# A change to a kernel

A Trainium2 kernel in raw Bass. Each change is traced through the code before it is run; then its result is given, and at the end why.

## The inputs

The reference program's inputs, by name, type and shape:

~~~text
x: float32 [32, 256, 128]
adj: float32 [32, 256, 256]
L0_gnn_w_se: float32 [3, 128]
L0_gnn_b_se: float32 [3]
L0_gnn_conv1_w: float32 [128, 128, 1]
L0_gnn_bn1_g: float32 [128]
L0_gnn_bn1_b: float32 [128]
L0_gnn_bn1_m: float32 [128]
L0_gnn_bn1_v: float32 [128]
L0_gnn_conv2_w: float32 [128, 128, 17]
L0_gnn_bn2_g: float32 [128]
L0_gnn_bn2_b: float32 [128]
L0_gnn_bn2_m: float32 [128]
L0_gnn_bn2_v: float32 [128]
L0_gnn_w_msg: float32 [128, 128]
L0_gnn_b_msg: float32 [128]
L0_gnn_w_ih: float32 [384, 256]
L0_gnn_b_ih: float32 [384]
L0_gnn_w_hh: float32 [384, 128]
L0_gnn_b_hh: float32 [384]
~~~

## The kernel

This version passes the check below. Parts that the changes do not touch are left out, as marked.

~~~python
from contextlib import ExitStack
import numpy as np
import concourse.bass as bass
from concourse import mybir
ALU = mybir.AluOpType
ACT = mybir.ActivationFunctionType
F32 = mybir.dt.float32
F32R = mybir.dt.float32r
P = 128
B = 32
N = 256
TAPS = 17
# ... lines 13 to 16 left out
C = GB * N
# ... lines 18 to 20 left out
JP = PAD // PH
CH = 512
NC = C // CH
MB = N // P
NB = CH // P
TG = TAPS // 4
SL = GB * J
QS = SL // NC
RUN = QS - 4 * JP
KIND = 16
# ... lines 31 to 38 stand in the diff
PRODUCTS = [
    (H3, S0123, True), (D2, S02, True), (D3, S13, False),
    (E1, S01, True), (F0, 0, True), (E3, S23, False),
    (F1, 1, False), (F2, 2, False), (F3, 3, False),
]
NP = len(PRODUCTS)
# ... lines 45 to 57 left out
def build(nc, xt_d, xn_d, adj_d, first_d, wsm_d, wcv_d, idn_d, bmsg_d, out_d):
    with ExitStack() as ctx:
        def sb(name, shape, dt=F32):
            return ctx.enter_context(nc.sbuf_tensor(name, shape, dt))
        def sem(name):
            return ctx.enter_context(nc.semaphore(name))
        x = sb("x", [P, C])
        xr = sb("xr", [P, 4, CH])
        xs, r = xr[:, 0:2, :], xr[:, 2:4, :]
        x_hi, x_lo = sb("x_hi", [P, C], F32R), sb("x_lo", [P, C], F32R)
# ... lines 68 to 74 stand in the diff
        cw_hi = sb("cw_hi", [P, TAPS + NSUM * TG, P], F32R)
        cw_lo = sb("cw_lo", [P, TAPS + NSUM * TG, P], F32R)
        w_hl = sb("w_hl", [P, 2, NW, P], F32R)
        w_hi, w_lo = w_hl[:, 0], w_hl[:, 1]
        first = sb("first", [P, P + MW + NPAR])
        w_first, wm, cst = first[:, 0:P], first[:, P:P + MW], first[:, P + MW:]
        idn = sb("idn", [P, P])
        vec = sb("vec", [P, NVEC])
        bias_rows = sb("bias_rows", [P, MW])
        idn4 = bias_rows[:, 0:P]
        S = sb("S", [P, Q, MB, 4, 4])
        sq3, sq, sqn = sb("sq3", [P, MB * 4, 3]), sb("sq", [P, MB * 4, 1]), sb("sqn", [P, MB * 4, 1])
# ... lines 87 to 96 stand in the diff
        mv = first[:, 96:P].rearrange("p (n s) -> p n s", s=2)
        rstd = mv[:, :, 1]
        shift = mv[:, :, 0].rearrange("p (n s) -> p n s", s=NB)
# ... lines 100 to 105 stand in the diff
        taps = xn
        tapsum = [x[:, i * CH:(i + 1) * CH].rearrange("p (g o) -> p g o", g=TG) for i in range(4)]
# ... lines 108 to 110 left out
        bmsg = z[0:2, 1, P:P + MW]
        w_hhr = z[:, 1, CH - P:CH]
        bank = [ctx.enter_context(nc.psum_tensor(f"bank{i}", [P, CH], F32)) for i in range(8)]
        conv1_bank = bank[0]
        msg_bank = [bank[1], bank[7]]
        lr_bank = [bank[6], bank[5]]
        turn_bank = [bank[6], bank[6], bank[6], bank[1]]
        turn_final_bank = [bank[0], bank[0], bank[1], bank[7]]
        r_bank, z_bank, in_bank, hn_bank = bank[2], bank[3], bank[4], bank[5]
        dist_bank = bank[2:6]
        z_final_bank = [bank[3], bank[2]]
        nmp_bank = bank[1]
        shared_bank, side_bank = bank[6], [bank[7], bank[0]]
# ... lines 124 to 144 left out
        nmp_done, mhi_ready, m_ready = sem("nmp_done"), sem("mhi_ready"), sem("m_ready")
        d_ready, vahi_ready, va_ready = sem("d_ready"), sem("vahi_ready"), sem("va_ready")
        h3hi_ready, h3_ready = sem("h3hi_ready"), sem("h3_ready")
        bn1_ready, idn_loaded, hhr_ready = sem("bn1_ready"), sem("idn_loaded"), sem("hhr_ready")
        elow_ready, ehigh_ready = sem("elow_ready"), sem("ehigh_ready")
# ... lines 150 to 156 stand in the diff
        bias_spread, bias_kept, bias_set = sem("bias_spread"), sem("bias_kept"), sem("bias_set")
        e_ready, ef_ready, vbhi_ready, vb_ready = sem("e_ready"), sem("ef_ready"), sem("vbhi_ready"), sem("vb_ready")
        slot_diff, slot_hi, slot_lo = sem("slot_diff"), sem("slot_hi"), sem("slot_lo")
        conv2_done, copy_ready, p_ready = sem("conv2_done"), sem("copy_ready"), sem("p_ready")
# ... lines 161 to 170 left out
        def chunk(t, k):
            return t[:, k * CH:(k + 1) * CH]
        def nodes(t, b, mb):
            return t[:, b * N + mb * P:b * N + (mb + 1) * P]
        def both_blocks(bank):
            return bank[:, 0:MB * MW].rearrange("p (m c) -> p m c", m=MB)
        def part(t, s, k):
            return t[:, s, k * QS:(k + 1) * QS]
        def early(t, s, n, k):
            return t[:, k * CH + s * QS:k * CH + (s + n) * QS].rearrange("p (s m) -> p s m", s=n)
        def late(t, s, k):
            return t[:, s - F0, k * QS:(k + 1) * QS]
# ... lines 183 to 194 stand in the diff
            return t.rearrange("p (h m b) -> p m h b", h=2, b=2)
# ... lines 196 to 202 stand in the diff
            return H[:, c, :].rearrange("p (k m) -> p k m", k=NC)[:, :, 2 * JP:2 * JP + RUN]
        def grid(t):
            return t.rearrange("p (k m) -> p k m", k=NC)
        def odd_e(k):
            return EF[:, k % 2, 0:4, :].rearrange("p (a two) (m h b) -> p a two m h b", two=2, h=2, b=2)[:, :, 1]
        def odd_nodes(k):
            return odd_e(k)[:, :, :, 1]
        def halved(k):
            return EF[:, k % 2, 0:4, :].rearrange("p (a two) j -> p a two j", two=2)[:, :, 0, :]
        def f32(ap):
            return ap.bitcast(F32)
        @block.sync
        def _(sp):
            def load_x(g, k):
                sp.dma_start(chunk(x, k), xt_d[g, :, k * CH:(k + 1) * CH]).then_inc(x_loaded[k], 16)
            def load_xs(g, k):
                sp.dma_start(xs[:, k % 2], xt_d[g, :, k * CH:(k + 1) * CH]).then_inc(xs_loaded[k % 2], 16)
# ... lines 220 to 222 left out
            def load_adj(g, pair):
                sp.dma_start(adj[:, pair % 2], adj_d[g, pair]).then_inc(adj_loaded[pair % 2], 16)
# ... lines 225 to 228 left out
            def store_last(g):
                def rows(a, b):
                    return out_d[g, :, a:b, :], xn[:, a:b, :]
                sp.wait_ge(out_ready, 4 * g + 1)
                sp.dma_start(*rows(0, NB)).then_inc(out_stored[0], 16)
                for k in (1, 2):
                    sp.wait_ge(act_out_ready, k)
                    sp.dma_start(*rows(NB * k, NB * k + NB)).then_inc(out_stored[k], 16)
                k = NC - 1
                sp.wait_ge(out_ready, 4 * g + 2)
                sp.dma_start(*rows(NB * k, NB * k + 2)).then_inc(out_stored[k], 16)
                sp.wait_ge(out_ready, 4 * g + 3)
                sp.dma_start(*rows(NB * k + 2, NB * k + NB)).then_inc(out_stored[k], 16)
            def load_adj_late(g, pair):
                sp.wait_ge(a_ready, 8 * g + 2 * pair - 2)
# ... lines 244 to 298 left out
        def _(pe):
            def mm(out, lhs, rhs, start=False, stop=False):
                return nc.tensor.matmul(out, lhs, rhs, start=start, stop=stop, skip_group_check=True)
            def three(out, w_h, w_l, v_h, v_l, start, stop):
                mm(out, w_h, v_h, start=start)
                mm(out, w_h, v_l)
                return mm(out, w_l, v_h, stop=stop)
# ... lines 306 to 314 left out
            def spread(bank, cols, start):
                rows = bmsg_r[:, :].rearrange("p (o d) -> p o d", o=1).broadcast_to([P, cols // MW, MW])
                return mm(bank[:, 0:cols].rearrange("p (m c) -> p m c", c=MW), ones_r[:, :], rows, start=start)
            def messages(g, b, first=False):
# ... lines 319 to 324 left out
                bank, k = msg_first_bank[b] if first else msg_bank[b % 2], b // 2
# ... lines 326 to 329 left out
                for mb in range(MB):
                    own = src.rearrange("p (n b) -> p b n", b=2)[:, b % 2, mb * P:(mb + 1) * P]
                    last = mm(out[:, mb], own, wm[:, :], stop=(mb == MB - 1))
                last.then_inc(msg_done, 1)
            def keep_bias():
                pe.wait_ge(msg_ready, 5)
                spread(msg_first_bank[4], MW, True).then_inc(bias_spread, 1)
# ... lines 337 to 346 left out
            def distances(g, q, first=False):
# ... lines 348 to 353 left out
                for mb in range(MB):
                    for i in range(4):
                        rows = slice(32 * i, 32 * i + KIND)
# ... lines 357 to 360 left out
            def gather(g, b, first):
                pair = b // 2
# ... lines 363 to 368 left out
                elif b % 2 == 0:
                    pe.wait_ge(m_ready, 4 * g + pair)
                for mb in range(MB):
                    last = mm(nmp_bank[:, :].rearrange("p (n b) -> p b n", b=2)[:, b % 2], msg[:, b, mb, :],
# ... lines 373 to 382 stand in the diff
                for wh, wl, s in taps:
                    at = HQ * (i >= NTE) + 2 * s
                    vh, vl = (t[:, i, :, at:at + RUN // 2] for t in (T_hi, T_lo))
                    last = three(bank, wh, wl, vh, vl, s == 0, False)
                last.then_inc(third_done, 1)
            def halves(n, extra, bank):
                slot, f = PRODUCTS[n][0:2]
                i = THIRD[slot]
                out = bank[:, :].rearrange("p (x h b) -> p h x b", h=2, b=2)
                for t in range(TG + extra):
                    w = TAPS - 1 if t == TG else (4 * t + f if f < 4 else TAPS + TG * (f - 4) + t)
                    m = t // 2
                    at = (2 * (t % 2) if i >= NTE else 1 + t % 2) * HQ + 2 * m
                    vh, vl = (v[:, i, :, at:at + RUN // 2].rearrange("p k (m b) -> p k m b", b=2) for v in (T_hi, T_lo))
                    last = three(out[:, t % 2].rearrange("p (k m) b -> p k m b", k=NC), cw_hi[:, w, :], cw_lo[:, w, :],
                                 vh, vl, False, t == TG + extra - 1)
                last.then_inc(conv2_done, 1)
            def conv2(g, n, first):
                slot, f, extra = PRODUCTS[n]
                if n == 0:
                    pe.wait_ge(h3_ready, 4 * g + 4)
                elif n == 1:
# ... lines 405 to 407 left out
                elif n == 3:
                    pe.wait_ge(vb_ready, 4 * g)
                if first:
                    pe.wait_ge(cw_ready, n + 1)
# ... lines 412 to 428 stand in the diff
                elif n in SIDES:
                    out = side_bank[SIDES.index(n)]
                else:
                    out = side_bank[PHASES.index(n) % 2]
                for t in range(TG + extra):
                    w = 4 * t if t == TG else (4 * t + f if f < 4 else TAPS + TG * (f - 4) + t)
                    if slot in THIRD:
                        vh, vl = (v[:, THIRD[slot], :, 2 * t:2 * t + RUN] for v in (T_hi, T_lo))
                    else:
                        vh, vl = (whole(v, slot, QS)[:, :, 2 * t:2 * t + RUN]
                                  for v in ((ec_hi, ec_lo) if slot < NE else (V_hi, V_lo)))
                    last = three(out[:, :], cw_hi[:, w, :], cw_lo[:, w, :], vh, vl, n in SHARED and t == 0,
                                 t == TG + extra - 1)
                last.then_inc(conv2_done, 1)
# ... lines 443 to 467 left out
            def mix_stage(g, first):
                for n in (0, 1, 3, 2, 4, 5, 6, 7, 8) if first else range(NP):
# ... lines 470 to 472 left out
                    elif n == 0:
# ... lines 474 to 478 left out
                    elif n == 2:
                        pe.wait_ge(exp_ready, 8 * g + 4)
                        pe.wait_ge(vb_ready, 4 * g)
                        third(g, 0)
# ... lines 483 to 488 stand in the diff
                        if n == 4:
                            pe.wait_ge(pre_ready, 2 * g)
                            distances(g, 1)
                        gather(g, n - 2, first)
# ... lines 493 to 503 stand in the diff
                if k >= 1:
                    pe.wait_ge(r_ready, 4 * g + k)
                part(r_bank, HHR, xk, start=True)
                if k >= 1:
                    pe.wait_ge(hn_ready, 4 * g + k)
                part(hn_bank, HHN, xk, start=True, stop=True)
                if k >= 1:
                    pe.wait_ge(z_ready, 4 * g + k)
                part(z_bank, HHZ, xk, start=True).then_inc(gx_done, 1)
# ... lines 513 to 518 left out
                if k >= 1:
                    part(r_bank, ICR, ck, stop=True).then_inc(rhn_done, 1)
# ... lines 521 to 530 left out
                if k == 0:
                    pe.wait_ge(c_ready, 4 * g + 4)
                    part(r_bank, ICR, ck, stop=True).then_inc(rhn_done, 1)
                part(in_bank, ICN, ck, stop=True).then_inc(in_done, 1)
                if k == 0 and not last:
                    conv1(g + 1, k)
                part(z_bank, ICZ, ck, stop=True).then_inc(z_done, 1)
            def turn(g, k, last):
# ... lines 539 to 541 left out
                elif k in (1, 2):
                    pe.wait_ge(y_ready, 4 * g + k)
                elif k == NC - 1 and not last:
                    pe.wait_ge(msg_ready, 8 * g + 15)
                for j in range(NB):
                    turned = nc.tensor.transpose(turn_bank[k][:, j * P:(j + 1) * P],
                                                 r[:, k % 2, j * P:(j + 1) * P], idn[:, :])
# ... lines 549 to 555 stand in the diff
                part(r_bank, HHR, xk, start=True)
                part(r_bank, IMR, mk)
                pe.wait_ge(hn_ready, 4 * g + k)
                part(hn_bank, HHN, xk, start=True, stop=True)
                part(r_bank, ICR, ck, stop=True).then_inc(rhn_done, 1)
                turn(g, k - 1, True)
                pe.wait_ge(narg_ready, 4 * g + k)
                part(in_bank, IMN, mk, start=True)
                part(in_bank, ICN, ck, stop=True).then_inc(in_done, 1)
                pe.wait_ge(z_ready, 4 * g + k)
                pe.wait_ge(r_ready, 4 * g + k + 1)
# ... lines 567 to 573 stand in the diff
                k = NC - 1
                pe.wait_ge(idn4_ready, 1)
# ... lines 576 to 598 left out
            def warm(out, n, blocks):
                rows = ones_r[:, :].rearrange("p (o d) -> p o d", o=1).broadcast_to([P, blocks, P])
# ... lines 601 to 621 left out
        def _(act):
            def v(c):
                return vec[:, c:c + 1]
            def split_x(g, k, first):
# ... lines 626 to 632 left out
                nc.scalar.activation(chunk(x_hi, k), src, ACT.Copy).then_inc(xhi_ready, 1)
            def relu1(g, k, first=False):
                act.wait_ge(conv1_done, 4 * g + k + 1)
                src = (conv1_first_bank[k] if first else conv1_bank)[:, :].rearrange("p (c m) -> p c m", c=PH)
                dst = H[:, :, k * QS + 2 * JP:k * QS + 2 * JP + RUN]
                nc.scalar.activation(dst, src, ACT.Relu, bias=v(SH1), scale=v(SC1)).then_inc(h_ready, 1)
            def message(g, b, first=False):
# ... lines 640 to 642 left out
                nc.scalar.activation(S[:, b // 4, :, b % 4, :], out[:, :, P:MW], ACT.Copy).then_inc(msg_ready, 1)
            def set_bias(g, b):
# ... lines 645 to 648 left out
                rows = bias_rows[:, :].rearrange("p (o d) -> p o d", o=1).broadcast_to([P, MB, MW])
                nc.scalar.activation(both_blocks(msg_bank[b % 2]), rows, ACT.Copy).then_inc(bias_set, 1)
            def keep_bias():
                act.wait_ge(bias_spread, 1)
                nc.scalar.activation(bias_rows[:, :], msg_first_bank[4][:, 0:MW], ACT.Copy).then_inc(bias_kept, 1)
            def operands(g, q, first=False):
# ... lines 655 to 658 left out
                nc.scalar.activation(LR[:, :, :], src[:, :].rearrange("p (i n) -> p i n", i=2),
                                     ACT.Copy).then_inc(lr_ready, 1)
            def weights(g, b):
                act.wait_ge(dist_done, 8 * g + b + 1)
                if b >= 4:
                    act.wait_ge(nmp_done, 8 * g + b - 3)
# ... lines 665 to 673 stand in the diff
            def d_hi(g, k):
                act.wait_ge(d_ready, 4 * g + k + 1)
                nc.scalar.activation(early(ec_hi, D2, 2, k), EF[:, k % 2, 8:10, :],
                                     ACT.Copy).then_inc(vahi_ready, 1)
            def slot_high(slot, src, done, n):
                act.wait_ge(done, n)
                dst = T_hi[:, THIRD[slot], :, 0:QS] if slot in THIRD else whole(V_hi, slot, QS)
# ... lines 681 to 696 stand in the diff
                if j == 0 and side == 0 and not first:
                    act.wait_ge(msg_ready, 8 * g + 8)
                elif j == 1:
                    act.wait_ge(p_ready, 2 * g + side + 1)
                elif j == 2:
# ... lines 702 to 709 stand in the diff
            def half(g, side, first):
                act.wait_ge(conv2_done, NP * g + (4 if first and side == 1 else SIDES[side] + 1))
                nc.scalar.activation(P1[:, side, :], side_bank[side][:, :], ACT.Identity, bias=v(SH2),
                                     scale=v(SC2)).then_inc(p_ready, 1)
            def relu2(g, c):
                act.wait_ge(t_ready, 4 * g + c + 1)
                nc.scalar.activation(phase(c_hi, c), inner(c), ACT.Relu).then_inc(chi_ready, 1)
# ... lines 717 to 722 left out
            def mix_stage(g, first):
                if first:
                    slot_high(E1, E_all[:, 1], elow_ready, 1)
                    act.wait_ge(hhr_loaded, 16)
                    nc.scalar.activation(w_hi[:, 1, :], w_hhr, ACT.Copy).then_inc(whi_ready, 1)
# ... lines 728 to 734 left out
                    nc.scalar.activation(tw_hi[:, 0:2 * NTE, :], tapsum3, ACT.Copy).then_inc(twhi_ready, 1)
# ... lines 736 to 760 left out
                    shared(g, 2, 1)
# ... lines 762 to 771 left out
                    return
                shared(g, 0, 0)
# ... lines 774 to 790 stand in the diff
                normalise_rows(g - 1, 0)
                normalise_rows(g - 1, 1)
# ... lines 793 to 814 left out
            def gru_stage(g, last):
                for k in range(NC):
# ... lines 817 to 848 left out
                    if final:
                        for h in range(2):
                            half = slice(h * N, (h + 1) * N)
# ... lines 852 to 856 left out
            act.dma_start(xr[:, 0], xt_d[0, :, 0:CH]).then_inc(xs_loaded[0], 16)
            rest = xr[:, 1:4, :].rearrange("p k n -> p (k n)")
            act.dma_start(rest, xt_d[0, :, CH:]).then_inc(xs_loaded[1], 16)
            act.wait_ge(first_loaded, 16)
            nc.scalar.activation(w_hi[:, 0, :], w_first, ACT.Copy).then_inc(whi_ready, 1)
            sums = cw_hi[:, TAPS:, :].rearrange("p (s g) o -> p s g o", g=TG)
            def sum_hi(s):
                nc.scalar.activation(sums[:, s], tapsum[s], ACT.Copy, scale=-1.0 if s == 2 else 1.0).then_inc(cwhi_ready, 1)
            def tap_hi(f):
                dst, src = (t[:, 0:TAPS - 1, :].rearrange("p (g k) o -> p g k o", k=4)[:, :, f] for t in (cw_hi, taps))
# ... lines 867 to 874 stand in the diff
                nc.scalar.activation(w_hi[:, NF:, :], w_rest.rearrange("p (a b) -> p a b", b=P),
                                     ACT.Copy).then_inc(whi_ready, 1)
# ... lines 877 to 885 left out
            nc.scalar.activation(cw_hi[:, TAPS - 1:TAPS, :], last_tap, ACT.Copy).then_inc(cwhi_ready, 1)
# ... lines 887 to 912 left out
        def _(pool):
            def rsqrt(dst, src, eps, n):
                shape = [P, dst.shape[1]]
                nc.gpsimd.tensor_tensor(dst, src, eps.broadcast_to(shape), ALU.add).then_inc(eps_added, 1)
                pool.wait_ge(eps_added, n)
                return nc.gpsimd.tensor_tensor(dst, dst, pconst[:, 2:3].broadcast_to(shape), ALU.pow)
            def pair(t, c):
                return t[:, c:c + 2]
            steps = [0]
            def step(dst, a, b, op):
                nc.gpsimd.tensor_tensor(dst, a, b, op).then_inc(pool_step, 1)
# ... lines 924 to 929 left out
            rsqrt(pair(vec, ISD1), pair(cst, V1), pconst[:, 0:1], 1).then_inc(eps_added, 1)
            pool.wait_ge(eps_added, 2)
            step(pair(vec, SC1), pair(vec, ISD1), pair(cst, G1), ALU.mult)
            step(pair(vec, TM1), pair(vec, SC1), pair(cst, M1), ALU.mult)
            nc.gpsimd.tensor_tensor(pair(vec, SH1), pair(cst, B1), pair(vec, TM1), ALU.subtract).then_inc(bn1_ready, 1)
            pool.wait_ge(bn1_ready, 1)
            half_c = pconst[:, 3:4]
            step(pair(vec, TM1), pair(cst, BIR), pair(cst, BHR), ALU.add)
            step(pair(vec, BR), pair(vec, TM1), half_c.broadcast_to([P, 2]), ALU.mult)
            nc.gpsimd.tensor_tensor(vec[:, BH:BH + 1], cst[:, BHN:BHN + 1], half_c, ALU.mult).then_inc(vec_ready, 1)
            def chunk_rstd(g, k):
                pool.wait_ge(mv_ready, 4 * g + k + 1)
                rsqrt(rstd[:, NB * k:NB * k + NB], mv[:, NB * k:NB * k + NB, 1], pconst[:, 1:2],
# ... lines 943 to 955 stand in the diff
                for k in range(NC):
# ... lines 957 to 962 left out
            for h in range(2):
                pool.wait_ge(eps_ready, h + 1)
                at = NB * (NC - 1) + 2 * h
                last = rstd[:, at:at + 2]
                nc.gpsimd.tensor_tensor(last, last, pconst[:, 2:3].broadcast_to([P, 2]), ALU.pow).then_inc(rstd_ready, 1)
        @block.vector
        def _(dve):
# ... lines 970 to 979 left out
            def setup_small():
                rows = H[:, :, :].rearrange("p c (k m) -> p (c k) m", k=NC)
                nc.vector.memset(f32(ones_r[:, :]), 0.0).then_inc(warm_ready, 1)
                dve.wait_ge(warm_ready, 1)
                nc.vector.memset(f32(ones_r[0:2, :]), 1.0).then_inc(warm_ready, 1)
                nc.vector.memset(rows[:, :, 0:2 * JP], 0.0)
                nc.vector.memset(rows[:, :, 2 * JP + RUN:QS], 0.0).then_inc(warm_ready, 1)
# ... lines 987 to 991 left out
                TT(w_lo[:, 0, :], w_first, f32(w_hi[:, 0, :]), ALU.subtract).then_inc(small_ready, 1)
            def setup_messages():
# ... lines 994 to 996 left out
                STT(bmsg_r[0:2, :], f32(bmsg_r[0:2, :]), con(KNM, 2), bmsg, ALU.mult,
                    ALU.add).then_inc(small_ready, 1)
# ... lines 999 to 1004 left out
            def setup_hhr_lo():
                dve.wait_ge(whi_ready, 2)
                TT(w_lo[:, 1, :], w_hhr, f32(w_hi[:, 1, :]), ALU.subtract).then_inc(hhr_ready, 1)
# ... lines 1008 to 1015 left out
            def setup_third():
                dst = tapsum3.rearrange("p (i s) o -> p i s o", i=NTE)
# ... lines 1018 to 1021 left out
            def setup_third_lo():
                dve.wait_ge(twhi_ready, 1)
                TT(tw_lo[:, 0:2 * NTE, :], tapsum3, f32(tw_hi[:, 0:2 * NTE, :]), ALU.subtract).then_inc(tw_ready, 1)
# ... lines 1025 to 1028 left out
            def setup_tap_lo(f, n):
                dve.wait_ge(cwhi_ready, n)
                dst, src, hi = (t[:, 0:TAPS - 1, :].rearrange("p (g k) o -> p g k o", k=4)[:, :, f]
                                for t in (cw_lo, taps, cw_hi))
                return STT(dst, src, -1.0 if f % 2 else 1.0, f32(hi), ALU.mult, ALU.subtract)
            def split_x(g, k, first):
                dve.wait_ge(xhi_ready, 4 * g + k + 1)
                src = chunk(x, k) if first else xs[:, k % 2]
                TT(chunk(x_lo, k), src, f32(chunk(x_hi, k)), ALU.subtract).then_inc(x_ready, 1)
            def shifted(a, n, q):
                flat = H[:, :, :].rearrange("p a b -> p (a b)")
                at = a * SL + q * QS + 2
                return flat[:, at:at + n * SL].rearrange("p (a b) -> p a b", a=n)[:, :, 0:QS]
            def early_differences(g, k):
                dve.wait_ge(h_ready, 4 * g + k + 1)
                TT(EF[:, k % 2, 8, :], part(H, 2, k), part(H, 3, k), ALU.subtract)
                TT(EF[:, k % 2, 9, :], part(H, 3, k), shifted(0, 1, k)[:, 0], ALU.subtract).then_inc(d_ready, 1)
# ... lines 1046 to 1054 left out
            def slots_e_high():
                flat = H[:, :, :].rearrange("p a b -> p (a b)")
# ... lines 1057 to 1065 left out
            def slot_low(slot, src, n):
                dve.wait_ge(slot_hi, n)
                dst, hi = ((t[:, THIRD[slot], :, 0:QS] for t in (T_lo, T_hi)) if slot in THIRD
                           else (whole(t, slot, QS) for t in (V_lo, V_hi)))
                TT(dst, src.rearrange("p (k m) -> p k m", k=NC), f32(hi), ALU.subtract).then_inc(slot_lo, 1)
            def late_differences_e(g, k):
                cols = slice(k * QS, (k + 1) * QS)
                TT(EF[:, k % 2, 0:2, :], H[:, 0:2, cols], H[:, 2:4, cols], ALU.subtract)
                TT(EF[:, k % 2, 2:4, :], H[:, 2:4, cols], shifted(0, 2, k), ALU.subtract).then_inc(e_ready, 1)
            def late_differences_f(g, k):
                dve.wait_ge(e_ready, 4 * g + k - 3)
                first_e = EF[:, k % 2, :, :].rearrange("p a b -> p (a b)")[:, 2:QS + 2]
# ... lines 1078 to 1086 stand in the diff
                TT(out[:, :, 0], even, odd, ALU.subtract)
                TT(out[:, :, 1, 0:HQ // 2 - 1], even[:, :, 1:], odd[:, :, 0:HQ // 2 - 1], ALU.subtract).then_inc(ef_ready, 1)
                dve.wait_ge(odd_step, 4 * g + k - 3)
                TT(ahead, ahead, behind, ALU.subtract).then_inc(third_ready, 1)
# ... lines 1091 to 1105 stand in the diff
                dve.wait_ge(t_ready, 4 * g + side + 1)
                out, own = (b[:, :].rearrange("p (x h b) -> p x h b", h=2, b=2) for b in (side_bank[side], shared_bank))
                odd = hn[:, 0, side * (CH // 2):(side + 1) * (CH // 2)].rearrange("p (x o b) -> p x o b", o=1, b=2)
                TT(out, own, odd.broadcast_to([P, CH // 4, 2, 2]), ALU.add).then_inc(copy_ready, 1)
            def rows(g, q, first=False):
                dve.wait_ge(msg_ready, 8 * g + 4 * q + 4)
                if not first or q == 1:
                    dve.wait_ge(lr_done, 2 * g + q)
                s = S[:, q].rearrange("p m b c -> p (m b) c")[:, :, 0:3]
                s2 = s.rearrange("p e (o c) -> p e o c", o=1).broadcast_to([P, MB * 4, 2, 3])
                left, right = (U[:, i].rearrange("p m b k -> p (m b) k") for i in range(2))
                hi, lo = (left[:, :, c:c + 6].rearrange("p e (o c) -> p e o c", o=2) for c in (0, 6))
                twice = right[:, :, 0:12].rearrange("p e (o h c) -> p e o h c", o=2, h=2)
                at = 6 * g + 3 * q
                nc.vector.tensor_copy(hi, s2)
                TT(sq3[:, :, :], s, s, ALU.mult).then_inc(rows_step, 1)
                dve.wait_ge(rows_step, at + 1)
                TT(lo, s2, f32(hi), ALU.subtract)
                TS(twice[:, :, :, 0, :], f32(hi), 2.0, None, ALU.mult)
                TT(sq[:, :, :], sq3[:, :, 0:1], sq3[:, :, 1:2], ALU.add).then_inc(rows_step, 1)
                dve.wait_ge(rows_step, at + 2)
                TS(twice[:, :, :, 1, :], f32(lo), 2.0, None, ALU.mult)
                for dst in (sqn[:, :, :], left[:, :, SQH:SQH + 1], right[:, :, SQH + 2:SQH + 3]):
                    last = STT(dst, sq[:, :, :], -1.0, sq3[:, :, 2:3], ALU.mult, ALU.subtract)
                last.then_inc(rows_step, 1)
                dve.wait_ge(rows_step, at + 3)
                TT(left[:, :, SQL:SQL + 1], sqn[:, :, :], f32(left[:, :, SQH:SQH + 1]), ALU.subtract)
                TT(right[:, :, SQL + 2:SQL + 3], sqn[:, :, :], f32(right[:, :, SQH + 2:SQH + 3]),
                   ALU.subtract).then_inc(rows_ready, 1)
            def mask(g, b):
                if b % 2 == 0:
                    dve.wait_ge(adj_loaded[b // 2 % 2], 32 * g + 16 * (b // 4) + 16)
                dve.wait_ge(exp_ready, 8 * g + b + 1)
                TT(A[b % 4], A[b % 4], adj[:, b // 2 % 2, b % 2].rearrange("p m n -> p (m n)"),
# ... lines 1140 to 1146 stand in the diff
                TT(inner(c), grid(P1[:, c % 2, :]), phase(x[:, :], c), ALU.add).then_inc(t_step, 1)
            def conv_sum(g, c, first):
                dve.wait_ge(conv2_done, NP * g + PHASES[c] + 1)
                dve.wait_ge(t_step, 4 * g + 4)
                STT(inner(c), grid(side_bank[c % 2][:, :]), v(SC2 if c < 2 else NSC2), inner(c), ALU.mult,
                    ALU.add).then_inc(t_ready, 1)
            def conv_lo(g, c):
                dve.wait_ge(chi_ready, 4 * g + c + 1)
                STT(phase(c_lo, c), inner(c), 0.0, f32(phase(c_hi, c)), ALU.max, ALU.subtract).then_inc(c_ready, 1)
            def node_rows(k):
                return xn[:, NB * k:NB * k + NB, :]
            def residual(g, k):
                dve.wait_ge(turn_done, 4 * g + k + 1)
                dve.wait_ge(xn_loaded[k], 16 * g + 16)
                STT(node_rows(k), node_rows(k), 4.0, turn_bank[k][:, :].rearrange("p (a d) -> p a d", a=NB), ALU.mult,
                    ALU.add).then_inc(y_ready, 1)
# ... lines 1163 to 1177 left out
            def norm_shift(g, k):
                at = slice(NB * k, NB * k + NB)
                dve.wait_ge(rstd_ready, 4 * g + k + 1)
                STT(mv[:, at, 0], mv[:, at, 0], -1.0, rstd[:, at], ALU.mult, ALU.mult).then_inc(shift_ready, 1)
            def final_chunk(g):
# ... lines 1183 to 1187 left out
                STT(hk, rk, 1.0, hk, ALU.add, ALU.mult).then_inc(gated_ready, 1)
                dve.wait_ge(gated_ready, 4 * g + k + 1)
                dve.wait_ge(in_done, 4 * g + k + 1)
                TT(hk, hk, in_bank[:, :], ALU.add).then_inc(narg_ready, 1)
# ... lines 1192 to 1194 left out
                TT(rk, chunk(x, k), hk, ALU.subtract).then_inc(diff_ready, 1)
# ... lines 1196 to 1198 left out
                for h in range(2):
                    half = slice(h * N, (h + 1) * N)
                    dve.wait_ge(z_ready, 4 * g + k + 1 + h)
                    STT(rk[:, half], zk[:, half], -1.0, rk[:, half], ALU.add, ALU.mult).then_inc(f_ready, 1)
                for h in range(2):
                    rows = range(NB * k + 2 * h, NB * k + 2 * h + 2)
# ... lines 1205 to 1213 left out
                    at = slice(rows[0], rows[0] + 2)
                    TS(rstd[:, at], mv[:, at, 1], 4.0 * EPS, None, ALU.add).then_inc(eps_ready, 1)
# ... lines 1216 to 1224 left out
            def mix_stage(g, prev):
# ... lines 1226 to 1228 left out
                def stats_done(k):
                    norm(lambda: dve.wait_ge(stats_ready, 4 * prev + k + 1))
# ... lines 1231 to 1291 left out
                late_differences(2)
                late_differences(3)
# ... lines 1294 to 1309 stand in the diff
                base(g, 2, first)
                norm_stats(prev, 3)
                stats_done(3)
# ... lines 1313 to 1316 left out
                norm_shift(prev, 0)
                norm_shift(prev, 1)
# ... lines 1319 to 1326 stand in the diff
                mask(g, 6)
                sums_lo(g, 1)
                add_third(g, 0)
                conv_lo(g, 0)
                mask(g, 7)
# ... lines 1332 to 1340 left out
            def gru_stage(g, last):
                for k in range(NC):
# ... lines 1343 to 1345 left out
                    rk, zk, hk = r[:, k % 2, :], z[:, k % 2, :], hn[:, k % 2, :]
                    if last and k == 2:
# ... lines 1348 to 1353 stand in the diff
                    if not last and k in (1, 2):
                        late_lo(g + 1, k - 1)
                    if not last and k == NC - 1:
                        early_differences(g + 1, k)
                        h3_lo(g + 1, k)
# ... lines 1359 to 1366 stand in the diff
                        early_differences(g + 1, k)
                        h3_lo(g + 1, k)
                    dve.wait_ge(n_ready, 4 * g + k + 1)
                    TT(rk, chunk(x, k), hk, ALU.subtract).then_inc(diff_ready, 1)
# ... lines 1371 to 1374 left out
                    STT(rk, zk, -1.0, rk, ALU.add, ALU.mult).then_inc(f_ready, 1)
# ... lines 1376 to 1394 left out
            TT(tapsum[4], tapsum[0], tapsum[3], ALU.add).then_inc(tapsum_ready, 1)
# ... lines 1396 to 1423 left out
    return negate, np.eye(P, dtype=np.float32)
# ... lines 1425 to 1460 left out
~~~

## The check

Each version is built for the chip and then run in the instruction-level simulator with its race detector on. The run must end, and the outputs must be finite and agree with the reference within bounds. A version can fail by a data race, a semaphore race, a deadlock, NaN or inf, wrong values, a read of memory that it has not written, or a refusal by the build. The simulator fills memory that was never written with NaN and refuses most reads of bytes that still belong to an earlier tile. The race detector takes semaphore waits and drains, with what follows from them, as order. Queue order serves between TensorE's matmuls and transposes, except in the row-tile case below; on another engine it does not order a compute instruction's write after an earlier compute instruction's read, whatever the distance. It also counts as data races, when nothing orders them, two engines on one PSUM bank and 32-partition quadrant, reads included; two matmuls from different row tiles of one tiling mode into one bank and quadrant; and two Pool instructions in which different Q7 cores both read or both write the same 16 partitions, the cores being counted from each operand's start partition. A wait on an engine's compute instruction covers its earlier compute instructions. Most reads of SBUF or PSUM bytes last written under another tensor's name are refused, padding included.

## Change 1, to the kernel above

~~~diff
--- before.py
+++ after.py
@@ -31,8 +31,9 @@
 Q = GB // 4
 MW = P + 4
 D2, D3, H3, F0, F1, F2, F3, E1, E3 = range(9)
-NE, NV, NT, NTE = 3, 2, 4, 2
-THIRD = {7: 0, 8: 1, 5: 2, 6: 3}
+NE, NV, NT, NTE = 3, 1, 5, 2
+THIRD = {7: 0, 8: 1, 3: 2, 5: 3, 6: 4}
+PAIRS = ((2, 0), (3, 2), (4, 3))
 HQ = QS // 2
 S01, S02, S13, S23, S0123 = range(4, 9)
 NSUM = 5
@@ -68,7 +69,7 @@
         xn = sb("xn", [P, C // P, P])
         adj = sb("adj", [P, 2, 2, MB, N])
         H = sb("H", [P, PH, SL])
-        EF = sb("EF", [P, 2, 11, QS])
+        EF = sb("EF", [P, 2, 12, QS])
         V_hi, V_lo = sb("V_hi", [P, NV, SL], F32R), sb("V_lo", [P, NV, SL], F32R)
         T_hi, T_lo = sb("T_hi", [P, NT, NC, 3 * HQ], F32R), sb("T_lo", [P, NT, NC, 3 * HQ], F32R)
         tw_hi, tw_lo = sb("tw_hi", [P, NT * 2, P], F32R), sb("tw_lo", [P, NT * 2, P], F32R)
@@ -87,10 +88,9 @@
         U = sb("U", [P, 2, MB, 4, 32], F32R)
         LR = sb("LR", [P, 2, N], F32R)
         msg = sb("msg", [P, GB, MB, P])
-        m_hi, m_lo = sb("m_hi", [P, 2 * CH], F32R), sb("m_lo", [P, 2 * CH], F32R)
         ec_hi, ec_lo = sb("ec_hi", [P, C + CH], F32R), sb("ec_lo", [P, C + CH], F32R)
         c_hi, c_lo = ec_hi[:, CH:], ec_lo[:, CH:]
-        ones_r, bmsg_r = m_hi[:, 0:P], m_hi[:, P:P + MW]
+        ones_r, bmsg_r = V_hi[:, 0, 0:P], V_hi[:, 0, P:P + MW]
         z, hn = sb("z", [P, 2, CH]), sb("hn", [P, 2, CH])
         A = [z[:, 0], r[:, 0], z[:, 1], r[:, 1]]
         stats = first[:, 0:96].rearrange("p (n s) -> p n s", s=6)
@@ -100,6 +100,7 @@
         pconst = sb("pconst", [P, 5])
         ef = EF[:, :, :, :].rearrange("p u a b -> p (u a b)")
         P1 = hn
+        f0_odd = EF[:, 0, 8:10, :].rearrange("p r j -> p (r j)")[:, 0:CH // 2]
         E_all = ef[:, 0:4 * SL].rearrange("p (c j) -> p c j", c=4)
         F_one = ef[:, 4 * SL:5 * SL]
         w_rest = ef[:, 0:(NW - NF) * P]
@@ -150,7 +151,7 @@
         hhr_loaded = sem("hhr_loaded")
         third_done, pre_ready = sem("third_done"), sem("pre_ready")
         odd_step, third_ready, vchi_ready, vc_ready = sem("odd_step"), sem("third_ready"), sem("vchi_ready"), sem("vc_ready")
-        thirds_kept = sem("thirds_kept")
+        thirds_kept, first_kept, add_ready = sem("thirds_kept"), sem("first_kept"), sem("add_ready")
         f_step = sem("f_step")
         tsum_ready, twhi_ready, tw_ready = sem("tsum_ready"), sem("twhi_ready"), sem("tw_ready")
         idn4_ready, eps_ready = sem("idn4_ready"), sem("eps_ready")
@@ -183,12 +184,15 @@
         def whole(t, s, width):
             if s < NE:
                 return t[:, 0:C].rearrange("p (k m) -> p k m", k=NC)[:, :, s * QS:s * QS + width]
-            return t[:, s - F0, :].rearrange("p (k m) -> p k m", k=NC)[:, :, 0:width]
+            return t[:, s - F1, :].rearrange("p (k m) -> p k m", k=NC)[:, :, 0:width]
         def pair_sums(t, k):
-            if k < 2:
-                at = k * (3 * HQ)
-                return (T_hi if t is m_hi else T_lo)[:, k].rearrange("p k m -> p (k m)")[:, at:at + CH]
-            return t[:, (k - 2) * CH:(k - 1) * CH]
+            if k < NC - 1:
+                at = (3 * HQ) * (k > 0)
+                return t[:, k].rearrange("p k m -> p (k m)")[:, at:at + CH]
+            flat = t[:, 3:5].rearrange("p a k m -> p a (k m)")
+            return flat[:, :, 6 * HQ:6 * HQ + CH // 2]
+        def nmp_as(t):
+            return nmp_bank[:, :] if len(t.shape) == 2 else nmp_bank[:, :].rearrange("p (a n) -> p a n", a=2)
         def tap_pairs(f):
             return taps[:, 0:TAPS - 1, :].rearrange("p (s two k) o -> p s two k o", two=2, k=4)[:, :, :, f]
         def nodes_apart(t):
@@ -196,7 +200,7 @@
         def nodes_woven(t):
             return t.rearrange("p (m h b) -> p m h b", h=2, b=2)
         def next_diff(k):
-            return EF[:, k % 2, 10, :].rearrange("p (a j) -> p a j", a=2)[:, :, 0:HQ - 2]
+            return EF[:, k % 2, 10:12, :].rearrange("p r (a j) -> p (r a) j", a=2)[:, 0:3, 0:HQ - 2]
         def phase(t, c):
             return t.rearrange("p (k c m) -> p c k m", k=NC, c=PH)[:, c]
         def inner(c):
@@ -373,10 +377,11 @@
                               A[b % 4][:, mb * N:(mb + 1) * N], start=(b % 2 == 0 and mb == 0), stop=(mb == MB - 1))
                 last.then_inc(nmp_done, 1)
             def third(g, i):
-                n = (3, 5, 7, 8)[i]
+                n = (3, 5, 4, 7, 8)[i]
                 if i == NTE:
                     pe.wait_ge(tw_ready, 2)
-                bank = dist_bank[(0, 1, 0, 0)[i]][:, CH // 2 * (i == 3):CH // 2 * (i == 3) + CH // 2]
+                at = CH // 2 * (i in (2, 4))
+                bank = dist_bank[(0, 1, 1, 0, 0)[i]][:, at:at + CH // 2]
                 taps = [(tw_hi[:, 2 * i + s], tw_lo[:, 2 * i + s], s) for s in range(2)]
                 if PRODUCTS[n][2]:
                     taps.append((cw_hi[:, TAPS - 1], cw_lo[:, TAPS - 1], 2))
@@ -412,17 +417,19 @@
                 if n == 0 and not first:
                     pe.wait_ge(y_ready, 4 * g - 1)
                 if n in (1, 2):
-                    pe.wait_ge(copy_ready, 6 * g + n)
+                    pe.wait_ge(copy_ready, n if first else 5 * g + 1 + n)
                 elif n == 3 and first:
                     pe.wait_ge(copy_ready, 2)
+                elif n == 4 and not first:
+                    pe.wait_ge(add_ready, g)
                 elif n >= 4:
-                    pe.wait_ge(copy_ready, 6 * g + (3, 4, 4, 5, 6)[n - 4])
+                    pe.wait_ge(copy_ready, (3, 4, 4, 5, 6)[n - 4] if first else 5 * g + (0, 4, 4, 5, 6)[n - 4])
                 if n in SHARED[1:] and not first:
                     pe.wait_ge(pre_ready, 2 * g - 2 + SHARED.index(n))
                     halves(n, extra, shared_bank)
                     return
-                if n >= 7 and not first:
-                    halves(n, extra, side_bank[n - 7])
+                if n in (4, 7, 8) and not first:
+                    halves(n, extra, side_bank[n == 8])
                     return
                 if n in SHARED:
                     out = shared_bank
@@ -483,6 +490,8 @@
                         third(g, 1)
                         turn_rows(g, 1)
                     elif n == 3:
+                        pe.wait_ge(vc_ready, 4 * g)
+                        third(g, 2)
                         gather(g, 0, first)
                         gather(g, 1, first)
                     elif n in (4, 6, 8):
@@ -493,11 +502,10 @@
                         gather(g, n - 1, first)
                     elif n == 5:
                         pe.wait_ge(exp_ready, 8 * g + 5)
-                        pe.wait_ge(vc_ready, 4 * g)
-                        third(g, 2)
                         third(g, 3)
+                        third(g, 4)
             def gates(g, k, last):
-                xk, mk, ck = ((f(a, k), f(b, k)) for f, a, b in ((chunk, x_hi, x_lo), (pair_sums, m_hi, m_lo), (chunk, c_hi, c_lo)))
+                xk, mk, ck = ((f(a, k), f(b, k)) for f, a, b in ((chunk, x_hi, x_lo), (pair_sums, T_hi, T_lo), (chunk, c_hi, c_lo)))
                 def part(out, w, v, start=False, stop=False):
                     return three(out[:, :], w_hi[:, w, :], w_lo[:, w, :], v[0], v[1], start, stop)
                 pe.wait_ge(x_ready, 4 * g + k + 1)
@@ -549,7 +557,7 @@
                 turned.then_inc(turn_done, 1)
             def gates_final(g):
                 k = NC - 1
-                xk, mk, ck = ((f(a, k), f(b, k)) for f, a, b in ((chunk, x_hi, x_lo), (pair_sums, m_hi, m_lo), (chunk, c_hi, c_lo)))
+                xk, mk, ck = ((f(a, k), f(b, k)) for f, a, b in ((chunk, x_hi, x_lo), (pair_sums, T_hi, T_lo), (chunk, c_hi, c_lo)))
                 def part(out, w, v, start=False, stop=False):
                     return three(out[:, :], w_hi[:, w, :], w_lo[:, w, :], v[0], v[1], start, stop)
                 pe.wait_ge(r_ready, 4 * g + k)
@@ -567,7 +575,7 @@
                 for h in range(2):
                     half = slice(h * N, (h + 1) * N)
                     for w, v in ((HHZ, xk), (IMZ, mk), (ICZ, ck)):
-                        last = three(z_final_bank[h][:, half], w_hi[:, w, :], w_lo[:, w, :], v[0][:, half], v[1][:, half],
+                        last = three(z_final_bank[h][:, half], w_hi[:, w, :], w_lo[:, w, :], *((t[:, half] if len(t.shape) == 2 else t[:, h]) for t in v),
                                      w == HHZ, w == ICZ)
                     last.then_inc(z_done, 1)
             def turn_final(g):
@@ -665,9 +673,9 @@
                 nc.scalar.activation(A[b % 4], dist_bank[b % 4][:, :], ACT.Exp).then_inc(exp_ready, 1)
             def sums_hi(g, pair):
                 act.wait_ge(nmp_done, 8 * g + 2 * pair + 2)
-                if pair < 2:
-                    act.wait_ge(conv2_done, NP * g + (4, 6)[pair])
-                nc.scalar.activation(pair_sums(m_hi, pair), nmp_bank[:, :], ACT.Copy).then_inc(mhi_ready, 1)
+                act.wait_ge(conv2_done, NP * g + (4, 6, 6, 9)[pair])
+                dst = pair_sums(T_hi, pair)
+                nc.scalar.activation(dst, nmp_as(dst), ACT.Copy).then_inc(mhi_ready, 1)
             def h3_hi(g, k):
                 act.wait_ge(h_ready, 4 * g + k + 1)
                 nc.scalar.activation(early(ec_hi, H3, 1, k)[:, 0], part(H, 3, k), ACT.Copy).then_inc(h3hi_ready, 1)
@@ -681,16 +689,19 @@
                 nc.scalar.activation(dst, src.rearrange("p (k m) -> p k m", k=NC), ACT.Copy).then_inc(slot_hi, 1)
             def late_hi(g, k):
                 act.wait_ge(ef_ready, 4 * g + k - 3)
-                nc.scalar.activation(V_hi[:, :, k * QS:(k + 1) * QS], EF[:, k % 2, 4:6, :], ACT.Copy)
+                nc.scalar.activation(V_hi[:, 0, k * QS:(k + 1) * QS], EF[:, k % 2, 4, :], ACT.Copy)
                 nc.scalar.activation(T_hi[:, 0:NTE, k, 0:HQ].rearrange("p a (m b) -> p a m b", b=2), odd_nodes(k), ACT.Copy)
                 nc.scalar.activation(T_hi[:, 0:NTE, k, HQ:], halved(k), ACT.Copy).then_inc(vbhi_ready, 1)
+            def keep_first(g):
+                act.wait_ge(third_done, 5 * g - 2)
+                nc.scalar.activation(f0_odd, dist_bank[1][:, CH // 2:], ACT.Copy).then_inc(first_kept, 1)
             def keep_thirds(g):
-                act.wait_ge(third_done, 4 * g)
+                act.wait_ge(third_done, 5 * g)
                 act.wait_ge(t_step, 4 * g + 4)
                 nc.scalar.activation(hn[:, 0, :], dist_bank[0][:, :], ACT.Copy).then_inc(thirds_kept, 1)
             def late_hi_f(g, k):
                 act.wait_ge(third_ready, 4 * g + k - 3)
-                nc.scalar.activation(T_hi[:, NTE:, k, 0:QS], EF[:, k % 2, 6:8, :], ACT.Copy)
+                nc.scalar.activation(T_hi[:, NTE:, k, 0:QS], EF[:, k % 2, 5:8, :], ACT.Copy)
                 nc.scalar.activation(T_hi[:, NTE:, k, QS:QS + HQ - 2], next_diff(k), ACT.Copy).then_inc(vchi_ready, 1)
             def shared(g, j, side, first=False):
                 act.wait_ge(conv2_done, NP * g + (3 if first and j == 1 else SHARED[j] + 1))
@@ -702,8 +713,10 @@
                     act.wait_ge(t_ready, 4 * g + side + 1)
                 nc.scalar.activation(side_bank[side][:, :], shared_bank[:, :], ACT.Copy).then_inc(copy_ready, 1)
             def pre(g, i):
-                act.wait_ge(third_done, 4 * g - 3 + i)
-                act.wait_ge(copy_ready, 6 * g + 2 * i + 2)
+                act.wait_ge(third_done, 5 * g - (4, 2)[i])
+                act.wait_ge(copy_ready, 5 * g + 3 + i)
+                if i == 1:
+                    act.wait_ge(add_ready, g)
                 src = dist_bank[i][:, 0:CH // 2].rearrange("p (x o b) -> p x o b", o=1, b=2).broadcast_to([P, CH // 4, 2, 2])
                 nc.scalar.activation(shared_bank[:, :].rearrange("p (x h b) -> p x h b", h=2, b=2), src,
                                      ACT.Copy).then_inc(pre_ready, 1)
@@ -774,17 +787,17 @@
                 late_hi(g, 2)
                 shared(g, 0, 1)
                 weights(g, 0)
+                late_hi(g, 3)
                 weights(g, 1)
-                late_hi(g, 3)
+                late_hi_f(g, 2)
+                late_hi_f(g, 3)
                 weights(g, 2)
                 weights(g, 3)
                 half(g, 0, first)
-                late_hi_f(g, 2)
                 pre(g, 0)
                 operands(g, 1)
                 half(g, 1, first)
-                late_hi_f(g, 3)
-                shared(g, 1, 0)
+                keep_first(g)
                 shared(g, 1, 1)
                 pre(g, 1)
                 sums_hi(g, 0)
@@ -867,8 +880,8 @@
                 nc.scalar.activation(dst, src, ACT.Copy, scale=-1.0 if f % 2 else 1.0).then_inc(cwhi_ready, 1)
             def pair_taps_hi():
                 act.wait_ge(tsum_ready, 2)
-                for i in (2, 3):
-                    last = nc.scalar.activation(tw_hi[:, 2 * i:2 * i + 2, :], tap_pairs(i)[:, :, 0], ACT.Copy)
+                for i, f in PAIRS:
+                    last = nc.scalar.activation(tw_hi[:, 2 * i:2 * i + 2, :], tap_pairs(f)[:, :, 0], ACT.Copy)
                 last.then_inc(twhi_ready, 1)
             def gates_hi():
                 act.wait_ge(gatesw_loaded, 16)
@@ -943,13 +956,14 @@
                       4 * g + k + 3).then_inc(rstd_ready, 1)
             pool.wait_ge(cw_ready, NP)
             step(tap_pairs(3)[:, :, 0], tap_pairs(3)[:, :, 0], tap_pairs(3)[:, :, 1], ALU.add)
+            nc.gpsimd.tensor_tensor(tap_pairs(0)[:, :, 0], tap_pairs(0)[:, :, 0], tap_pairs(0)[:, :, 1], ALU.add)
             nc.gpsimd.tensor_tensor(tap_pairs(2)[:, :, 0], tap_pairs(2)[:, :, 0], tap_pairs(2)[:, :, 1], ALU.add)
             nc.gpsimd.tensor_scalar(tap_pairs(3)[:, :, 0], tap_pairs(3)[:, :, 0], -1.0, None,
                                     ALU.mult).then_inc(tsum_ready, 1)
             pool.wait_ge(tsum_ready, 2)
             pool.wait_ge(twhi_ready, 2)
-            for f in (2, 3):
-                at = slice(2 * f, 2 * f + 2)
+            for i, f in PAIRS:
+                at = slice(2 * i, 2 * i + 2)
                 last = nc.gpsimd.tensor_tensor(tw_lo[:, at, :], tap_pairs(f)[:, :, 0], f32(tw_hi[:, at, :]), ALU.subtract)
             last.then_inc(tw_ready, 1)
             with pool.Fori(0, NG - 1) as g:
@@ -1078,9 +1092,10 @@
                 e = [EF[:, k % 2, i, :] for i in range(8)]
                 TT(nodes_apart(e[7]), nodes_woven(e[3]), nodes_woven(first_e), ALU.subtract)
                 TT(nodes_apart(e[6]), nodes_woven(e[2]), nodes_woven(e[3]), ALU.subtract)
-                TT(EF[:, k % 2, 4:6, :], EF[:, k % 2, 0:2, :], EF[:, k % 2, 1:3, :], ALU.subtract).then_inc(f_step, 1)
+                TT(nodes_apart(e[5]), nodes_woven(e[0]), nodes_woven(e[1]), ALU.subtract)
+                TT(e[4], e[1], e[2], ALU.subtract).then_inc(f_step, 1)
                 dve.wait_ge(f_step, 4 * g + k - 3)
-                ahead, behind = EF[:, k % 2, 6:8, 0:HQ], EF[:, k % 2, 6:8, HQ:]
+                ahead, behind = EF[:, k % 2, 5:8, 0:HQ], EF[:, k % 2, 5:8, HQ:]
                 TT(next_diff(k), ahead[:, :, 2:], behind[:, :, 0:HQ - 2], ALU.subtract).then_inc(odd_step, 1)
                 even, odd = odd_e(k)[:, :, :, 0], odd_nodes(k)
                 out = halved(k).rearrange("p a (s m b) -> p a s m b", s=2, b=2)
@@ -1091,15 +1106,22 @@
             def late_lo(g, k):
                 cols = slice(k * QS, (k + 1) * QS)
                 dve.wait_ge(vbhi_ready, 4 * g + k - 3)
-                TT(V_lo[:, :, cols], EF[:, k % 2, 4:6, :], f32(V_hi[:, :, cols]), ALU.subtract)
+                TT(V_lo[:, 0, cols], EF[:, k % 2, 4, :], f32(V_hi[:, 0, cols]), ALU.subtract)
                 lo, hi = (t[:, 0:NTE, k, 0:HQ].rearrange("p a (m b) -> p a m b", b=2) for t in (T_lo, T_hi))
                 TT(lo, odd_nodes(k), f32(hi), ALU.subtract)
                 TT(T_lo[:, 0:NTE, k, HQ:], halved(k), f32(T_hi[:, 0:NTE, k, HQ:]), ALU.subtract).then_inc(vb_ready, 1)
             def late_lo_f(g, k):
                 dve.wait_ge(vchi_ready, 4 * g + k - 3)
-                TT(T_lo[:, NTE:, k, 0:QS], EF[:, k % 2, 6:8, :], f32(T_hi[:, NTE:, k, 0:QS]), ALU.subtract)
+                TT(T_lo[:, NTE:, k, 0:QS], EF[:, k % 2, 5:8, :], f32(T_hi[:, NTE:, k, 0:QS]), ALU.subtract)
                 TT(T_lo[:, NTE:, k, QS:QS + HQ - 2], next_diff(k), f32(T_hi[:, NTE:, k, QS:QS + HQ - 2]),
                    ALU.subtract).then_inc(vc_ready, 1)
+            def add_first(g):
+                dve.wait_ge(conv2_done, NP * g + 4)
+                dve.wait_ge(first_kept, g)
+                dve.wait_ge(p_ready, 2 * g + 1)
+                out, own = (b[:, :].rearrange("p (x h b) -> p x h b", h=2, b=2) for b in (side_bank[0], shared_bank))
+                odd = f0_odd.rearrange("p (x o b) -> p x o b", o=1, b=2)
+                TT(out, own, odd.broadcast_to([P, CH // 4, 2, 2]), ALU.add).then_inc(add_ready, 1)
             def add_third(g, side):
                 dve.wait_ge(conv2_done, NP * g + 6)
                 dve.wait_ge(thirds_kept, g)
@@ -1140,7 +1162,8 @@
                    ALU.mult).then_inc(a_ready, 1)
             def sums_lo(g, pair):
                 dve.wait_ge(mhi_ready, 4 * g + pair + 1)
-                TT(pair_sums(m_lo, pair), nmp_bank[:, :], f32(pair_sums(m_hi, pair)),
+                dst = pair_sums(T_lo, pair)
+                TT(dst, nmp_as(dst), f32(pair_sums(T_hi, pair)),
                    ALU.subtract).then_inc(m_ready, 1)
             def base(g, c, first):
                 dve.wait_ge(p_ready, 2 * g + c % 2 + 1)
@@ -1294,16 +1317,19 @@
                 late_lo(g, 2)
                 mask(g, 0)
                 late_lo(g, 3)
+                late_lo_f(g, 2)
+                late_lo_f(g, 3)
                 residual(prev, NC - 1)
                 mask(g, 1)
                 norm_stats(prev, 0)
                 mask(g, 2)
+                mask(g, 3)
+                add_first(g)
                 norm_stats(prev, 1)
                 for k in range(NC):
                     dve.wait_ge(x_loaded[k], 16 * g + 16)
                 base(g, 0, first)
                 stats_done(1)
-                mask(g, 3)
                 norm_mean(0)
                 norm_mean(1)
                 norm_stats(prev, 2)
@@ -1319,8 +1345,6 @@
                 sums_lo(g, 0)
                 norm_shift(prev, 2)
                 norm_shift(prev, 3)
-                late_lo_f(g, 2)
-                late_lo_f(g, 3)
                 mask(g, 4)
                 mask(g, 5)
                 conv_sum(g, 0, first)
@@ -1348,6 +1372,8 @@
                         normalise(g, 0)
                     if not last and k == 0:
                         split_x(g + 1, 0, False)
+                    if not last and k == 2:
+                        rows(g + 1, 0)
                     dve.wait_ge(r_ready, 4 * g + k + 1)
                     dve.wait_ge(hn_ready, 4 * g + k + 1)
                     STT(hk, rk, 1.0, hk, ALU.add, ALU.mult).then_inc(gated_ready, 1)
@@ -1359,8 +1385,6 @@
                     dve.wait_ge(gated_ready, 4 * g + k + 1)
                     dve.wait_ge(in_done, 4 * g + k + 1)
                     TT(hk, hk, in_bank[:, :], ALU.add).then_inc(narg_ready, 1)
-                    if not last and k == 2:
-                        rows(g + 1, 0)
                     if k >= 1:
                         residual(g, k - 1)
                     if not last and k < NC - 1:
~~~

### Trace

1. Hunks in order.
- Constants: NV 2→1, NT 4→5, `THIRD` gains slot 3 (F0) at index 2, F2→3, F3→4; `PAIRS`.
- `EF` 11→12 rows; `T_*`, `tw_*` grow, `V_*` shrink.
- `m_hi/m_lo` removed; `ones_r`, `bmsg_r` alias `V_hi[:, 0]`.
- `f0_odd` aliases `EF[:, 0, 8:10]`.
- Semaphores `first_kept`, `add_ready`.
- `whole` uses `s - F1`; `pair_sums` all in T; `nmp_as`; `next_diff` three rows.
- PE: five `third`s, new `copy_ready` counts, product 4 through `halves`, `third(g, 2)` at n == 3, `gates` read T, 3-D slices in `gates_final`.
- ACT: `sums_hi` waits, `late_hi`, `keep_first`, `pre` waits, new order, `shared(g, 1, 0)` removed, `PAIRS`.
- Pool: `tap_pairs(0)` sum, `PAIRS`.
- DVE: differences in rows 4..7, `add_first`, `sums_lo`, new order, `rows(g + 1, 0)` earlier.

2. Sizes. `TG` = 4, `tapsum` has CH = 512, NC = 4, so C = 2048 and GB = 8. `odd_e` and `halves` need 4·2·(RUN/2) = 512, so RUN = 128 and QS = 128 + 4·JP. `f0_odd` takes 256 of 2·QS columns, which fits. `nmp_as` gives [2, 256], matching `flat[:, :, 6*HQ:6*HQ+256]`, inside 12·HQ. SBUF change per partition: −8192 (m), −8·SL (V), +96·HQ (T), +2048 (tw), +8·QS (EF). With QS near 136 that is about −8192 −4352 +6528 +2048 +1088, a net shrink.

3. `copy_ready`. Graph 0 gives 6. A later graph gave shared(0,0), (0,1), (1,0), (1,1) and two `add_third`; it now gives 5, with base 5g+1. For g = 1: shared(0,0)→7, (0,1)→8, (1,1)→9, add_third→10, 11. conv2 n=1,2 wait 7, 8; n=5,6 wait 9; n=7,8 wait 10, 11. For g = 2 the base is 11 and n=1 waits 12. `pre(g,0)` waits 5g+3 = 8, `pre(g,1)` 5g+4 = 9. All counts match their producers.

4. `third_done`. Issue order is i = 0,1,2,3,4, base 5(g−1). `pre(0)` waits 5g−4 (third 0), `keep_first` and `pre(1)` wait 5g−2 (third 2), `keep_thirds` 5g (third 4). `pre(1)` reads `dist_bank[1][:, 0:256]`; third 2 writes 256:512 of that bank, and the wait for third 2 keeps them apart. Third 2's `start` clears bits over the bank; the Trainium skill, "PSUM — Partial Sum Buffer", states that this clears bits and not data, so third 1's finished sum survives. The next PE write to `dist_bank[1]` is `distances(g, 1)` after `pre_ready ≥ 2g`; `keep_first` precedes `pre(g,1)` on ACT, so that wait covers it.

5. Deadlock around n == 3. PE waits `vc_ready ≥ 4g`, now from `late_lo_f(g,3)` after `late_lo(g,3)`. That needs `late_hi_f(g,3)`, placed after `weights(g,1)`, which needs only `dist_done`; the old n == 2 wait `exp_ready ≥ 8g+4` shows the distances come earlier. conv2 n=4 waits `add_ready ≥ g`. `add_first` needs `conv2_done ≥ 9g+4` (product 3), `first_kept` (third 2) and `p_ready 2g+1` (product 1). The old PE waited at n=4 on `copy_ready 6g+3`, from `shared(g,1,0)`, which waited on product 3; product 3 therefore precedes that wait. `mask(g,3)` before `add_first` needs `adj_loaded[1] `, pair 1, as `mask(g,2)` does. `third(g,2)` waits `tw_ready ≥ 2` earlier than before, fed by setup only. No cycle appears.

6. `f0_odd` against EF rows 8:10. Earlier readers are `d_hi` and its low part for k = 0, 2 of graph g; product 1 consumes D2 (its waits are left out), and `half(g,0)` waits on product 1 before `keep_first`. `early_differences(g+1, 0)` rewrites these rows after `h_ready`, which follows conv1(g+1) on PE, after the `add_ready` wait. Closed by that chain.

7. `shared_bank` with `add_first`. DVE now reads bank6 in `add_first` once `conv2_done ≥ 9g+4`, `first_kept ≥ g`, `p_ready ≥ 2g+1`. ACT still runs `shared(g, 1, 1)`, which copies `shared_bank` to `side_bank[1]`. Its printed waits are `conv2_done ≥ 9g + SHARED[1]+1` and `p_ready ≥ 2g+2`. `conv2` handles n=3 under `pre_ready ≥ 2g−2+index`, and `pre(g,0)` fills the bank with third 0 (product 3), so SHARED[1] = 3 and the wait is 9g+4.

8. Is there an order between these two reads? ACT order: `half(g,1)`, `keep_first(g)`, `shared(g,1,1)`, `pre(g,1)`. DVE learns of ACT up to `keep_first` only; `shared(g,1,1)` comes after it. `add_first` has no wait on `copy_ready`. On DVE before it, `mask(g,3)` waits on `exp_ready 8g+4`, earlier on ACT still. In the other direction, `shared(g,1,1)` has no wait on `add_ready`; the `add_ready` wait sits in `pre(g,1)`, one instruction later. `conv2_done ≥ 9g+4` comes from PE before PE waits on `add_ready`, so it carries nothing. For g = 1: both reads are released by `conv2_done` = 13 and `keep_first`. Before the change both copies out of bank6 for j = 1 ran on ACT; now one runs on DVE. The same skill page states that two engines on one bank and quadrant collide, ScalarE read against VectorE read included, and the check counts this as a data race. Both operands span all 128 partitions of bank6. Lines 702 to 709 of `shared` are printed and hold no further wait.

9. `add_first` write to `side_bank[0]`: `half(g,0)` read is covered by `p_ready 2g+1`; PE's `halves(4)` waits `add_ready`. `halves` accumulates with start False onto a DVE-written seed; product 1 wrote that bank without start after earlier matmuls, the bit history through `msg_bank[1]` lies in lines left out. Each TT has one PSUM input.

10. `ones_r`/`bmsg_r` in `V_hi[:, 0, 0:260]`, formerly slot F0, now F1. Graph 0's `slot_high(F1)` overwrites them; readers include `spread`, `warm` and `keep_bias`. Their order against that write lies in lines left out.

11. `pair_sums`. Pair 2 lands in T[2] (F0, read by product 4 and third 2): wait 9g+6 covers it. Pair 3 lands in T[3:5], read by products 7, 8: wait 9g+9. PE's `gather` for pair 3 precedes `sums_hi(3)` and pair 3's `m_ready` is needed only by gates and by the later `set_bias(g+1, 0)`, so the later wait closes no cycle. The next graph's `late_hi_f(2)` overwrites T[2:5] chunk 2 (from 6·HQ), after `weights(g+1,1)` or mix-stage work behind the final gates on PE.

12. Pool. `tap_pairs(0)` sum is covered by the `tsum_ready` increment two instructions later; all operands start at partition 0, and it follows `cw_ready ≥ NP`. `rows(g+1,0)` carries its own `msg_ready` and `lr_done` waits.

13. Weighing. Shapes, counts and space hold. The unordered ACT and DVE reads of `shared_bank` in steps 7 and 8 lack a happens-before edge on every schedule, first at g = 1. The alias in step 10 is a possible earlier race in graph 0, of the same kind. The forecast is a data race, a PSUM bank conflict on bank6 between `shared(g, 1, 1)` and `add_first(g)`.

Verdict before the run: it fails with a data race (chance of passing: 7 in 100).

### Result

The version failed with a data race.

~~~text
PsumBankConflict: PSUM bank conflict (core 0): DVE READ(bank6) and the earlier Activation READ(bank6) both use PSUM bank 6, partitions 0-31, and nothing orders them: the earlier instruction is Activation instruction #173 and engine DVE is only synchronized with Activation instructions through #172.
Prior Instruction I-1636 : ACT Activation wait:S[p_ready]>=R[Activation_tmp_1619] out=[dt.float32@bank0_set:[[512, 128], [1, 512]]] in=[dt.float32@bank6_set:[[512, 128], [1, 512]], 0, 1, 0] func=ActivationFunctionType.Copy  update:S[copy_ready]++1
Current Instruction I-2343 : DVE TensorTensor wait:S[p_ready]>=R[DVE_tmp_2243] out=[dt.float32@bank7_set:[[512, 128], [1, 512]]] in=[dt.float32@bank6_set:[[512, 128], [1, 512]], dt.float32@EF_set+1088:[[3264, 128], [2, 128], [0, 2], [1, 2]]] op=AluOpType.add  update:S[add_ready]++1
~~~

## Trying a fix

Steps 7 and 8 found it: Activation #173, I-1636, is the bank6 copy in `shared(g, 1, 1)`, and DVE's I-2343 is `add_first`, synchronized only through #172. `add_first` must wait for that copy's `copy_ready` count, 5g+4, which asks nothing new of ACT.

~~~diff
--- before.py
+++ after.py
@@ -1119,4 +1119,5 @@
                 dve.wait_ge(conv2_done, NP * g + 4)
                 dve.wait_ge(first_kept, g)
+                dve.wait_ge(copy_ready, 5 * g + 4)
                 dve.wait_ge(p_ready, 2 * g + 1)
                 out, own = (b[:, :].rearrange("p (x h b) -> p x h b", h=2, b=2) for b in (side_bank[0], shared_bank))
~~~

Graph g's copies reach 5g+2, 5g+3 and 5g+4, so the new wait covers `shared(g, 1, 1)`, and `pre(g, 1)` already waits for `add_ready`. The copy needs only product 3 and `half(g, 1)`, so no cycle arises; DVE's own increments of `copy_ready` come later. The risk is a fault hidden behind this one, likeliest the pair sums in `T_hi` and `T_lo` against `late_hi_f` or `late_lo_f` in left-out lines. Chance of passing: 77 in 100.

The patched version passed the check.

The pass confirms that the new `copy_ready` wait orders the two reads of bank6 and closes no cycle; the patched version was not run on a chip. The patch cures the fault and keeps the whole change. It gives up only DVE's freedom to start `add_first` before ACT's copy ends; the `first_kept` and `p_ready` waits beside it are now implied. "needs only product 3 and `half(g, 1)`" leaves out that ACT also issues the copy behind `keep_first(g)`. The pair-sum risk rested on left-out lines, as the forecast said, and no such fault showed.

## Why change 1 failed

The rule comes from the Trainium skill, "PSUM — Partial Sum Buffer": two engines must not access one bank and quadrant at once, read against read included. Before the change, `shared(g, 1, 0)` and `shared(g, 1, 1)` both ran on ACT, so one engine made both reads at that stage. A chip would be harmed whenever the reads overlap: that page reports `PSUM_COLLISION`, status 1004, and wrong read data (not run).

The trace in hindsight. Step 8 decided it, naming the reported pair and the `add_ready` wait that stands one instruction too late. One remark there is false: the rest of `shared` was said to "hold no further wait", yet it holds `act.wait_ge(t_ready, 4 * g + side + 1)`, which applies to `j == 2` and not to this copy.

The message settles step 2's estimate: offset 1088 = 8·136 and row 3264 = 2·12·136 give QS = 136. Step 2 also credits `odd_e` with fixing RUN, which is not so: `odd_e` spans QS columns and does not use RUN, while `halves` does fix it.

Step 7 inferred `SHARED[1] = 3` from use. Steps 5, 6, 9, 10 and 11 rested partly on left-out lines, step 11's "needed only by gates" among them. The patched version keeps step 10's `V_hi` alias and step 9's seeded accumulation, and the check accepted both.

To carry over. When a read of a PSUM bank moves to another engine, list the accesses that the other engines, the old one among them, make to the same bank and quadrant, reads included, and check that a semaphore wait or a chain of waits orders each against the moved read. A wait placed before the next write does not cover a read issued ahead of it.
